# A change to a kernel

A Trainium2 kernel in Tile for eight cores. Each change is traced through the code before it is run; then its result is given, and at the end why.

## The inputs

From the reference program:

~~~python
kernel_name = 'mk_macaron_d1_jaxref_r4_5c4b86'
~~~

The reference program's inputs, by name, type and shape, before any split over the cores:

~~~text
L0_attn_x: bfloat16 [2, 2048, 256]
L0_attn_W_dq: bfloat16 [256, 64]
L0_attn_W_uq: bfloat16 [64, 256]
L0_attn_W_dkv: bfloat16 [256, 64]
L0_attn_W_uk: bfloat16 [64, 256]
L0_attn_W_uv: bfloat16 [64, 256]
L0_attn_W_o: bfloat16 [256, 256]
L0_ffn_wqkv: bfloat16 [2, 256, 1536]
L0_ffn_q_scale: bfloat16 [2, 64]
L0_ffn_k_scale: bfloat16 [2, 64]
L0_ffn_wo: bfloat16 [2, 512, 256]
L0_ffn_ln_g: bfloat16 [2, 256]
L0_ffn_ln_b: bfloat16 [2, 256]
L0_ffn_w1: bfloat16 [2, 256, 1364]
L0_ffn_b1: bfloat16 [2, 1364]
L0_ffn_w2: bfloat16 [2, 682, 256]
L0_ffn_b2: bfloat16 [2, 256]
~~~

## The kernel

This version passes the check below.

~~~python
import ml_dtypes
import numpy as np
import concourse.bass as bass
from concourse import mybir
A = mybir.ActivationFunctionType
O = mybir.AluOpType
X = mybir.AxisListType.X
F16 = mybir.dt.float16
F32 = mybir.dt.float32
BF = mybir.dt.bfloat16
GROUP = [list(range(8))]
T = 512
HALO = 128
NEG = -1.0e30
MSC = 64.0
def input_shard_spec():
    return {
        "L0_attn_x": ("core_a", ("core_b", "hbm"), None),
        "L0_attn_W_uq": (None, ("core_a", "core_b", "hbm")),
        "L0_attn_W_uk": (None, ("core_a", "core_b", "hbm")),
        "L0_attn_W_uv": (None, ("core_a", "core_b", "hbm")),
    }
def _tables():
    half = np.arange(32, dtype=np.float64) * 2
    inv = 1.0 / 10000.0 ** (half / 64)
    base = (half + 0.4 * 64) / (1.4 * 64)
    pos = np.arange(-HALO, T, dtype=np.float64)
    ang = pos[None] * inv[:, None]
    sc = base[:, None] ** ((pos[None] - 192) / 64)
    cq, sq = 8.0 * np.cos(ang) * sc, 8.0 * np.sin(ang) * sc
    ck, sk = np.cos(ang) / sc, np.sin(ang) / sc
    rep = lambda t: np.tile(t, (4, 1))
    rope = np.stack([rep(cq), rep(sq), rep(ck), rep(sk)], 1).astype(np.float32)
    eye = np.eye(128)
    kk, qq = np.arange(128)[:, None], np.arange(128)[None]
    tri = np.where(kk <= qq, 0.0, NEG)
    blk = np.kron(np.eye(4), np.ones((32, 32)))
    kbias = np.zeros((128, 1))
    kbias[16::32] = MSC
    mats = np.concatenate([m.astype(np.float64) for m in (eye, eye - 1 / 256, -np.ones((128, 128)) / 256, np.ones((128, 128)) / 256, blk, -eye / MSC, tri.T, tri, kbias)], 1)
    return rope.astype(np.float16), mats.astype(ml_dtypes.bfloat16)
class Net:
    def __init__(self, tc, ins, outs, P, PS):
        self.turns = {}
        self.pre = None
        self.tc, self.nc, self.ins, self.outs, self.P, self.PS = tc, tc.nc, ins, outs, P, PS
    def turn(self, key, n):
        c = self.turns.get(key, 0)
        self.turns[key] = c + 1
        return c % n
    def big(self, dt=F32, shape=None):
        t = f"big{self.turn('big', self.nbig)}"
        return self.PS.tile(shape or [128, 2, 512], dt, name=t, tag=t, bufs=1)
    def one(self, dt=F32, shape=None):
        t = f"one{self.turn('one', self.none)}"
        return self.PS.tile(shape or [128, 512], dt, name=t, tag=t, bufs=1)
    def tmp(self, shape, dt, tag, bufs=2):
        t = f"{tag}_{self.turn(tag, bufs)}"
        return self.P.tile(shape, dt, name=t, tag=t, bufs=1)
    def keep(self, shape, dt, name):
        return self.P.tile(shape, dt, name=name, tag=name, bufs=1)
    def warm(self, out, n):
        for _ in range(n):
            self.nc.tensor.matmul(out, self.eyeb, self.matb[:, 0:out.shape[-1]], start=True, stop=True, skip_group_check=True)
    def after(self, inst, prev, why):
        self.tc.add_manual_dep(inst.ins, prev.ins.name, mybir.DependencyInfo(mybir.DependencyClass.NoSync, mybir.DependencyReason.DATA), reason=why)
    def setup(self):
        nc, ins, keep = self.nc, self.ins, self.keep
        rope, mats = _tables()
        nc.scalar.preload_act_table_set("natural_log_exp_and_others")
        self.slot = (nc.gpsimd.partition_id() + 7) % 8
        xin = keep([128, 4, 256], BF, "xin")
        nc.sync.dma_start(out=xin[:], in_=ins["L0_attn_x"].rearrange("a (p t) d -> p (a t) d", p=128))
        self.xin = xin
        matb = keep([128, 1025], BF, "matb")
        mats_d = nc.inline_tensor(mats)
        nc.scalar.dma_start(out=matb[:], in_=mats_d[:, :])
        self.matb = matb
        mat = lambda i: matb[:, 128 * i:128 * i + 128]
        self.eyeb, self.cen, self.mcen, self.var1, self.blk, self.meye = [mat(i) for i in range(6)]
        self.triq, self.trik = mat(6), mat(7)
        self.tri2 = matb[:, None, 768:1024].rearrange("p a (b c) -> p a b c", b=2).to_broadcast([128, 2, 2, 128])
        self.raw, self.wqkv, self.wqk = [], [], []
        wsrc = [ins["L0_ffn_wqkv"][l].rearrange("(k p) f -> p k f", p=128) for l in range(2)]
        self.raw = [self.tmp([128, 2, 1024], BF, "raw", 2) for l in range(2)]
        self.wqkv = [keep([128, 2, 512], BF, f"wv{l}") for l in range(2)]
        nc.sync.dma_start(out=self.raw[0][:], in_=wsrc[0][:, :, 0:1024])
        rows = keep([48, 128], BF, "rows")
        nc.gpsimd.memset(rows[:], 0.0)
        for n, r in (("L0_ffn_q_scale", 0), ("L0_ffn_k_scale", 4)):
            nc.gpsimd.dma_start(out=rows[r:r + 4, :].rearrange("r (j d) -> r j d", j=4), in_=ins[n].rearrange("l (h d) -> (l h) d", h=2)[:, None, :].to_broadcast([4, 4, 32]))
        for n, r in (("L0_ffn_ln_g", 8), ("L0_ffn_ln_b", 12), ("L0_ffn_b2", 16)):
            nc.gpsimd.dma_start(out=rows[r:r + 4, :], in_=ins[n].rearrange("l (k p) -> (l k) p", p=128))
        b1d = ins["L0_ffn_b1"]
        for l in range(2):
            for g in range(2):
                nc.gpsimd.dma_start(out=rows[20 + 11 * l + 5 * g:25 + 11 * l + 5 * g, :], in_=b1d[l, 682 * g:682 * g + 640].rearrange("(c p) -> c p", p=128))
            nc.gpsimd.dma_start(out=rows[30 + 11 * l:31 + 11 * l, :].rearrange("r (g f) -> r g f", g=2)[:, :, 0:42], in_=b1d[l:l + 1, :].rearrange("l (g f) -> l g f", g=2)[:, :, 640:682])
        ropef = keep([128, 4, HALO + T], F16, "ropef")
        rope_d = nc.inline_tensor(rope)
        nc.scalar.dma_start(out=ropef[:], in_=rope_d[:, :, :])
        self.ropef = ropef
        cst = keep([128, 5], F32, "cst")
        flag_d = nc.inline_tensor(np.ascontiguousarray(np.broadcast_to(np.array([[0, 1], [1, 1], [1, 1], [1, 0], [0, 1], [1, 1], [1, 1], [1, 0]], np.float32)[:, None, :], (8, 128, 2))))
        pid = nc.scalar.partition_id()
        nc.scalar.dma_start(out=cst[:, 3:5], in_=flag_d[bass.ds(pid, 1), :, :].rearrange("a p f -> p (a f)"))
        nc.vector.memset(cst[:, 1:2], 1e-5)
        nc.vector.memset(cst[:, 2:3], 1e-30)
        self.kbias, self.eps, self.tiny, self.flag, self.next = [cst[:, i:i + 1] for i in range(5)]
        nc.scalar.dma_start(out=self.wqkv[0][:], in_=wsrc[0][:, :, 1024:1536])
        self.wo = [keep([128, 4, 256], BF, f"wo{l}") for l in range(2)]
        self.w2 = [keep([128, 6, 256], BF, f"w2{l}") for l in range(2)]
        self.w1, self.b1, self.w1b = [None, None], [None, None], [None, None]
        self.wqk, self.tab, self.tah = [None, None], [None, None], [None, None]
        self.load_ff(0, nc.sync)
        nc.sync.dma_start(out=self.raw[1][:], in_=wsrc[1][:, :, 0:1024])
        nc.scalar.dma_start(out=self.wqkv[1][:], in_=wsrc[1][:, :, 1024:1536])
        eye16 = keep([128, 128], F16, "eye16")
        nc.vector.tensor_copy(eye16[:], self.eyeb)
        self.eye16 = eye16[:]
        nc.vector.tensor_copy(cst[:, 0:1], matb[:, 1024:1025])
        self.x16 = keep([128, 2, 1 + HALO + T], F16, "x16")
        self.xm16 = keep([128, 2, 1 + T], F16, "xm16")
        self.r32 = keep([128, 2, T], F32, "r32")
        self.x32 = keep([128, 2, T], F32, "x32")
        self.QK = [keep([128, 2, 2, HALO + T], F16, f"QK{p}") for p in range(2)]
        self.vA = keep([128, 5, 8, 65], F16, "vA")
        nc.vector.memset(self.vA[:, 1:5, :, 64:65], 1.0)
        nc.vector.tensor_copy(self.vA[:, 0, :, 64:65], self.flag[:, None, :].to_broadcast([128, 8, 1]))
        self.hT = keep([128, 6, T], F16, "hT")
        nc.gpsimd.memset(self.hT[:, 5, :], 0.0)
        self.rls = keep([128, 16, 2, 4], F32, "rls")
        self.onesb = keep([128, 1], BF, "onesb")
        nc.vector.memset(self.onesb[:], 1.0)
        self.load_x()
        self.cols = keep([128, 48], F32, "cols")
        self.colb = keep([128, 48], BF, "colb")
        tp = self.one(BF, [128, 48])
        nc.tensor.transpose(tp[:], rows[:], self.eyeb[0:48, 0:48])
        nc.vector.tensor_copy(self.cols[:], tp[:])
        nc.vector.tensor_copy(self.colb[:], tp[:])
        self.b2 = lambda l, k: self.cols[:, 16 + 2 * l + k:17 + 2 * l + k]
        self.prep_qk(0)
    def prep_qk(self, l):
        nc, keep = self.nc, self.keep
        wp = keep([128, 2, 2, 2, 2, 128], BF, f"wqk{l}")
        for two in range(2):
            nc.vector.tensor_copy(wp[:].rearrange("p k w q t (h d) -> p (k w q) t h d", h=4)[:, :, two, :, :],
                                  self.raw[l][:].rearrange("p k (w h t d) -> p (k w) h t d", w=4, h=4, t=2)[:, :, :, two, :])
        eng = nc.vector
        tab = keep([128, 2, 2, 2, T], F16, f"tab{l}")
        tah = keep([128, 2, 2, HALO], F16, f"tah{l}")
        for t in range(2):
            for h in range(2):
                cq, ck = self.cols[:, 2 * l + h:2 * l + h + 1], self.cols[:, 4 + 2 * l + h:5 + 2 * l + h]
                eng.tensor_scalar(tab[:, t, h, 0, :], self.ropef[:, t, HALO:], cq, None, op0=O.mult)
                eng.tensor_scalar(tab[:, t, h, 1, :], self.ropef[:, 2 + t, HALO:], ck, None, op0=O.mult)
                eng.tensor_scalar(tah[:, t, h, :], self.ropef[:, 2 + t, 0:HALO], ck, None, op0=O.mult)
        self.wqk[l], self.tab[l], self.tah[l] = wp, tab, tah
    def load_ff(self, l, eng):
        nc, ins = self.nc, self.ins
        self.w1b[l] = self.tmp([128, 2, 1364], BF, "w1b", 1)
        eng.dma_start(out=self.w1b[l][:], in_=ins["L0_ffn_w1"][l].rearrange("(k p) f -> p k f", p=128))
        eng.dma_start(out=self.wo[l][:], in_=ins["L0_ffn_wo"][l].rearrange("(k p) f -> p k f", p=128))
        nc.gpsimd.memset(self.w2[l][:, 5, :], 0.0)
        eng.dma_start(out=self.w2[l][:, 0:5, :], in_=ins["L0_ffn_w2"][l, 0:640].rearrange("(k p) f -> p k f", p=128))
        eng.dma_start(out=self.w2[l][0:42, 5, :], in_=ins["L0_ffn_w2"][l, 640:682])
    def prep_ff(self, l):
        nc, keep, w1b = self.nc, self.keep, self.w1b[l]
        w1 = keep([128, 2, 11, 128], F16, f"w1s{l}")
        w1p = keep([128, 2, 128], BF, f"w1p{l}")
        nc.gpsimd.memset(w1p[:], 0.0)
        for g in range(2):
            nc.gpsimd.tensor_copy(w1p[:, :, 64 * g:64 * g + 42], w1b[:, :, 682 * g + 640:682 * g + 682])
        for k in range(2):
            lg = self.cols[:, 8 + 2 * l + k:9 + 2 * l + k]
            nc.vector.tensor_scalar(w1[:, k, 0:10, :].rearrange("p (g c) f -> p g (c f)", g=2), w1b[:, k, :].rearrange("p (g f) -> p g f", g=2)[:, :, 0:640], lg, None, op0=O.mult)
            nc.vector.tensor_scalar(w1[:, k, 10, :], w1p[:, k, :], lg, None, op0=O.mult)
        pb = self.one()
        for c in range(11):
            for k in range(2):
                if c < 10:
                    o = 128 * c if c < 5 else 682 + 128 * (c - 5)
                    lh = w1b[:, k, o:o + 128]
                else:
                    lh = w1p[:, k, :]
                nc.tensor.matmul(pb[:, c:c + 1], lh, self.colb[:, 12 + 2 * l + k:13 + 2 * l + k], start=(k == 0), stop=(k == 1))
        b1 = keep([128, 11], F32, f"b1{l}")
        nc.vector.tensor_tensor(b1[:], pb[:, 0:11], self.cols[:, 20 + 11 * l:31 + 11 * l], op=O.add)
        self.w1[l], self.b1[l] = w1, b1
    def load_mla(self):
        nc, ins, keep = self.nc, self.ins, self.keep
        wd = keep([128, 2, 128], BF, "wd")
        nc.sync.dma_start(out=wd[:, :, 0:64], in_=ins["L0_attn_W_dq"].rearrange("(k p) f -> p k f", p=128))
        nc.sync.dma_start(out=wd[:, :, 64:128], in_=ins["L0_attn_W_dkv"].rearrange("(k p) f -> p k f", p=128))
        wu = keep([128, 2, 64], BF, "wu")
        wuv = keep([128, 2, 32], BF, "wuv")
        nc.gpsimd.memset(wu[:], 0.0)
        nc.gpsimd.memset(wuv[:], 0.0)
        for h in range(2):
            nc.sync.dma_start(out=wu[0:64, h, 32 * h:32 * h + 16], in_=ins["L0_attn_W_uq"][:, 16 * h:16 * h + 16])
        nc.sync.dma_start(out=wu[64:128, 0, :].rearrange("p (h d) -> p h d", h=2)[:, :, 0:16], in_=ins["L0_attn_W_uk"].rearrange("p (h d) -> p h d", h=2))
        nc.sync.dma_start(out=wuv[64:128, :, 0:16], in_=ins["L0_attn_W_uv"].rearrange("p (h d) -> p h d", h=2))
        nc.gpsimd.tensor_scalar(wu[0:64], wu[0:64], 0.25, None, op0=O.mult)
        woA = keep([128, 2, 256], BF, "woA")
        nc.sync.dma_start(out=woA[:], in_=ins["L0_attn_W_o"].rearrange("(k p) f -> p k f", p=128))
        eye32 = keep([128, 128], F32, "eye32")
        nc.gpsimd.tensor_copy(eye32[:], self.eyeb)
        self.wd, self.wu, self.wuv, self.woA, self.eye32 = wd, wu, wuv, woA, eye32[:]
    def norm(self, src, w):
        nc = self.nc
        xc = self.big()[:, :, 0:w]
        for k in range(2):
            nc.tensor.matmul(xc[:, k, :], self.cen, src(k), start=True, stop=False)
            nc.tensor.matmul(xc[:, k, :], self.mcen, src(1 - k), start=False, stop=True)
        sq = self.tmp([128, 2, w], BF, "sq")
        nc.scalar.activation(sq[:], xc, A.Square)
        va = self.one(shape=[128, w])
        self.warm(va[:], 3)
        for k in range(2):
            nc.tensor.matmul(va[:], self.var1, sq[:, k, :], start=(k == 0), stop=(k == 1))
        rs = self.tmp([128, w], F32, "rs", 3)
        ln = nc.scalar.activation(rs[:], va[:], A.Ln, bias=self.eps)
        if self.pre is not None:
            self.after(ln, self.pre, "table set ahead of the norm")
        last = nc.scalar.activation(rs[:], rs[:], A.Exp, scale=-0.5)
        return xc, rs, last
    def normed(self, src, out, w):
        xc, rs, last = self.norm(src, w)
        self.nc.vector.tensor_tensor(out, xc, rs[:, None, :].to_broadcast([128, 2, w]), op=O.mult)
        return last
    def halo_exchange(self):
        nc, tc = self.nc, self.tc
        send = self.tmp([128, 2, 129], F16, "hsend")
        nc.vector.tensor_scalar(send[:], self.r32[:, :, T - 129:T], self.next, None, op0=O.mult)
        ev = self.tmp([128, 8, 2, 129], F16, "hev", 1)
        with tc.collective(replica_groups=GROUP, shared_outs=[ev[:]], sems=1) as cc:
            (recv,) = cc.sems
            cc.remote_dma_broadcast_einops(ev[:], send[:], remote_sem=recv, repeat="R p k f -> S p R k f")
            cc.wait_inc(recv, 16, acquire=[ev[:]])
        self.recv = nc.gpsimd.tensor_copy(self.x16[:, :, 0:129], ev[:, bass.ds(self.slot, 1), :, :].rearrange("p a k f -> p (a k) f"))
    def col_exchange(self):
        nc, tc = self.nc, self.tc
        send = self.tmp([128, 2], F16, "csend")
        nc.vector.tensor_scalar(send[:], self.r32[:, 1, T - 1:T].to_broadcast([128, 2]), self.next, None, op0=O.mult)
        ev = self.tmp([128, 8, 2], F16, "cev")
        with tc.collective(replica_groups=GROUP, shared_outs=[ev[:]], sems=1) as cc:
            (recv,) = cc.sems
            cc.remote_dma_broadcast_einops(ev[:], send[:], remote_sem=recv, repeat="R p f -> S p R f")
            cc.wait_inc(recv, 16, acquire=[ev[:]])
        nc.gpsimd.tensor_copy(self.xm16[:, 1, 0:1], ev[:, bass.ds(self.slot, 1), 0:1].rearrange("p a f -> p (a f)"))
    def rope(self, ps, w, cos, sin, dst):
        nc = self.nc
        raw = self.tmp([128, 2, w], F16, "rawqk", 3)
        nc.scalar.activation(raw[:], ps, A.Copy, scale=0.0625)
        sq = self.tmp([128, 2, w], BF, "sq")
        nc.vector.tensor_tensor(sq[:], raw[:], raw[:], op=O.mult)
        ss = self.one(shape=[128, w])
        self.warm(ss[:], 2)
        for h in range(2):
            nc.tensor.matmul(ss[:], self.blk, sq[:, h, :], start=(h == 0), stop=(h == 1))
        m1 = self.tmp([128, 2, w], F16, "m1", 1)
        m2 = self.tmp([128, 2, w], F16, "m2", 1)
        rot = self.tmp([128, 2, w], F16, "qn", 3)
        v = lambda t: t[:].rearrange("p h (g n) -> p h g n", g=2)
        nc.vector.tensor_tensor(v(m1), v(raw), cos, op=O.mult)
        nc.vector.tensor_tensor(v(m2), v(raw), sin, op=O.mult)
        nc.vector.tensor_tensor(rot[:, 0, :], m1[:, 0, :], m2[:, 1, :], op=O.subtract)
        nc.vector.tensor_tensor(rot[:, 1, :], m1[:, 1, :], m2[:, 0, :], op=O.add)
        rn = self.tmp([128, w], F32, "rs", 3)
        ln = nc.scalar.activation(rn[:], ss[:], A.Ln, bias=self.tiny)
        if self.pre is not None:
            self.after(ln, self.pre, "table set ahead of the norm")
        nc.scalar.activation(rn[:], rn[:], A.Exp, scale=-0.5)
        nc.vector.tensor_scalar(rn[:], rn[:], 16e12, None, op0=O.min)
        dst(v(rot), rn[:].rearrange("p (g n) -> p g n", g=2))
    def qk_w(self, l, which, p, half, k):
        return self.wqk[l][:, k, which, p, half, :]
    def xcols(self, k, lo, n):
        c = 129 + lo - k
        return self.x16[:, k, c:c + n]
    def proj(self, l, p, hf):
        nc, o = self.nc, 256 * hf
        ps = self.big()
        for h in range(2):
            for qk in range(2):
                for k in range(2):
                    nc.tensor.matmul(ps[:, h, 256 * qk:256 * qk + 256], self.qk_w(l, qk, p, h, k), self.xcols(k, o, 256), start=(k == 0), stop=(k == 1))
        tab = self.tab[l]
        def dst(rot, rn):
            if p == 0 or hf == 1:
                fin = nc.gpsimd.tensor_tensor(self.QK[p][:, :, :, HALO + o:HALO + o + 256], rot, rn[:, None, :, :].to_broadcast([128, 2, 2, 256]), op=O.mult)
                self.after(fin, self.recv, "the halo is needed sooner")
            else:
                for qk, eng in ((1, nc.vector), (0, nc.gpsimd)):
                    eng.tensor_tensor(self.QK[p][:, :, qk, HALO + o:HALO + o + 256], rot[:, :, qk], rn[:, qk:qk + 1, :].to_broadcast([128, 2, 256]), op=O.mult)
        self.rope(ps[:], 512, tab[:, 0, :, :, o:o + 256], tab[:, 1, :, :, o:o + 256], dst)
    def proj_halo(self, l):
        nc = self.nc
        ps = self.one(shape=[128, 2, 256])
        for h in range(2):
            for p in range(2):
                for k in range(2):
                    nc.tensor.matmul(ps[:, h, 128 * p:128 * p + 128], self.qk_w(l, 1, p, h, k), self.xcols(k, -HALO, HALO), start=(k == 0), stop=(k == 1))
        tah = self.tah[l]
        def dst(rot, rn):
            for p in range(2):
                nc.vector.tensor_tensor(self.QK[p][:, :, 1, 0:HALO], rot[:, :, p, :], rn[:, p:p + 1, :].to_broadcast([128, 2, HALO]), op=O.mult)
        bc = lambda t: tah[:, t, :, None, :].to_broadcast([128, 2, 2, HALO])
        self.rope(ps[:], 256, bc(0), bc(1), dst)
    def layer(self, l):
        nc = self.nc
        self.oT = self.tmp([128, 4, T], F16, "oT", 1)
        self.pr = {}
        self.proj(l, 0, 0)
        self.vproj(l, 2)
        self.proj(l, 1, 0)
        self.vproj(l, 1)
        self.proj_halo(l)
        self.scores(1, 0, 0, 8)
        self.scores(1, 0, 1)
        self.vproj(l, 0)
        self.scores(1, 1, 0, 4)
        self.scores(1, 1, 1)
        self.scores(0, 0, 0)
        self.mix(1, 0)
        self.scores(0, 0, 1)
        self.mix(1, 1)
        self.scores(0, 1, 0)
        self.scores(0, 1, 1)
        self.mix(0, 1)
        self.wo_part(l, 254, T)
        self.col_exchange()
        if self.w1[l] is None:
            self.prep_ff(l)
        if self.wqk[1] is None:
            self.prep_qk(1)
        self.mix(0, 0)
        tail, head = (255, T), (0, 255)
        h16, last = self.shifted(*tail)
        self.wo_part(l, 0, 254)
        self.feed(l, *tail, h16, last)
        h16, last = self.shifted(*head)
        self.feed_out(l, *tail)
        if l == 0:
            self.halo_exchange()
        self.feed(l, *head, h16, last)
        if l == 0:
            self.vproj(1, 4)
            self.proj(1, 0, 1)
        self.feed_out(l, *head)
        if l == 0:
            self.vproj(1, 3)
            self.proj(1, 1, 1)
        if l == 0 and self.w1[1] is None:
            self.load_ff(1, nc.sync)
            self.load_mla()
    def shifted(self, a, b):
        h16 = self.tmp([128, 2, b - a], F16, "h16")
        return h16, self.normed(lambda k: self.xm16[:, k, 1 - k + a:1 - k + b], h16[:], b - a)
    def wo_part(self, l, a, b):
        nc, n = self.nc, b - a
        wo = (self.big() if n > 256 else self.one(shape=[128, 2, 256]))[:, :, 0:n]
        for m in (1, 0):
            for k in range(4):
                nc.tensor.matmul(wo[:, m, :], self.wo[l][:, k, 128 * m:128 * m + 128], self.oT[:, k, a:b], start=(k == 0), stop=(k == 3))
        nc.vector.tensor_tensor(self.r32[:, :, a:b], wo, self.r32[:, :, a:b], op=O.add)
        nc.scalar.activation(self.xm16[:, :, 1 + a:1 + b], self.r32[:, :, a:b], A.Copy)
    def feed(self, l, a, b, h16, prev):
        nc, sl, b1, n = self.nc, slice(a, b), self.b1[l], b - a
        mm = lambda c, out: [nc.tensor.matmul(out, self.w1[l][:, k, c, :], h16[:, k, :], start=(k == 0), stop=(k == 1)) for k in range(2)]
        gelus = []
        for c in (10, 0, 1, 2, 3, 4):
            gg = self.tmp([128, 257], F16, "gg", 3)[:, 0:n]
            if c == 10:
                pa = self.one()[:, 0:n]
                self.warm(pa, 4)
                mm(10, pa)
                g = nc.scalar.activation(gg[0:42, :], pa[64:106, :], A.Gelu, bias=b1[64:106, 10:11])
                nc.vector.scalar_tensor_tensor(self.hT[0:42, 5, sl], pa[0:42, :], b1[0:42, 10:11], gg[0:42, :], op0=O.add, op1=O.mult)
            else:
                if c % 2:
                    pg, pa = self.one()[:, 0:n], self.one()[:, 0:n]
                else:
                    ps = self.big()[:, :, 0:n]
                    pg, pa = ps[:, 1, :], ps[:, 0, :]
                mm(5 + c, pg)
                mm(c, pa)
                g = nc.scalar.activation(gg, pg, A.Gelu, bias=b1[:, 5 + c:6 + c])
                nc.vector.scalar_tensor_tensor(self.hT[:, c, sl], pa, b1[:, c:c + 1], gg, op0=O.add, op1=O.mult)
            self.after(g, prev, "gelu after the other table set")
            gelus.append(g)
        pre = nc.scalar.preload_act_table_set("natural_log_exp_and_others")
        for g in gelus:
            self.after(pre, g, "table set after the last gelu")
        self.pre = pre
    def feed_out(self, l, a, b):
        nc, sl, n = self.nc, slice(a, b), b - a
        y = self.big()[:, :, 0:n]
        self.warm(y[:, 0, :], 2)
        for m in range(2):
            for k in range(6):
                nc.tensor.matmul(y[:, m, :], self.w2[l][:, k, 128 * m:128 * m + 128], self.hT[:, k, sl], start=(k == 0), stop=(k == 5))
            nc.vector.scalar_tensor_tensor(self.r32[:, m, sl], y[:, m, :], self.b2(l, m), self.r32[:, m, sl], op0=O.add, op1=O.add)
            if l == 0:
                nc.scalar.activation(self.own16()[:, m, sl], self.r32[:, m, sl], A.Copy)
        if l == 1:
            nc.vector.scalar_tensor_tensor(self.x32[:, :, sl], self.r32[:, :, sl], 0.5, self.x32[:, :, sl], op0=O.mult, op1=O.add)
    def vproj(self, l, t):
        nc = self.nc
        ps = self.one()
        for k in range(2):
            nc.tensor.matmul(ps[:], self.xcols(k, 128 * (t - 1), 128), self.wqkv[l][:, k, :], start=(k == 0), stop=(k == 1))
        nc.scalar.activation(self.vA[:, t, :, 0:64], ps[:].rearrange("p (h d) -> p h d", h=8), A.Copy)
    def scores(self, hf, p, jj, warm=0):
        nc, i0 = self.nc, 2 * hf
        s = self.big()
        if warm:
            self.warm(self.one()[:], warm)
        for j in range(2):
            nc.tensor.matmul(s[:, j, :].rearrange("p (a b c) -> p a b c", a=2, b=2), self.eyeb, self.tri2, start=True, stop=True, skip_group_check=True)
        for kt, i, c, n in ((i0, i0, 0, 128), (i0 + 1, i0, 128, 256), (i0 + 2, i0 + 1, 384, 128)):
            for h in range(2):
                for j in range(2):
                    r = slice(64 * jj + 32 * j, 64 * jj + 32 * j + 32)
                    nc.tensor.matmul(s[:, j, c:c + n], self.QK[p][r, h, 1, 128 * kt:128 * kt + 128],
                                     self.QK[p][r, h, 0, HALO + 128 * i:HALO + 128 * i + n], start=False, stop=True, skip_group_check=True)
        if self.safe:
            for j in range(2):
                for qi in range(2):
                    self.subtract_max(s, j, qi, slice(64 * jj + 32 * j, 64 * jj + 32 * j + 32), i0 + qi, p)
        pr = self.tmp([128, 4, 2, 128], BF, "probs", 7)
        nc.scalar.activation(pr[:].rearrange("p a b c -> p (a b c)"), s[:].rearrange("p a b -> p (a b)"), A.Exp)
        self.pr[hf, 2 * p + jj] = pr
    def subtract_max(self, s, j, qi, r, i, p):
        nc, QK = self.nc, self.QK[p]
        sq = self.one(shape=[128, 256])
        for kt in range(2):
            nc.tensor.matmul(sq[:, 128 * kt:128 * kt + 128], self.eyeb, self.triq if kt else self.trik, start=True, stop=True, skip_group_check=True)
        for h in range(2):
            nc.tensor.matmul(sq[:], QK[r, h, 0, HALO + 128 * i:HALO + 128 * i + 128], QK[r, h, 1, 128 * i:128 * i + 256], start=False, stop=True, skip_group_check=True)
        m = self.tmp([128, 1], F32, "lmax", 2)
        nc.vector.tensor_reduce(m[:], sq[:], axis=X, op=O.max)
        neg = self.tmp([128, 128], BF, "lneg", 2)
        nc.vector.tensor_scalar(neg[:], m[:].to_broadcast([128, 128]), -1.0, None, op0=O.mult)
        for kt in range(2):
            c = 256 * qi + 128 * kt
            nc.tensor.matmul(s[:, j, c:c + 128], neg[:], self.eyeb, start=False, stop=True, skip_group_check=True)
    def mix(self, hf, qi):
        nc, i = self.nc, 2 * hf + qi
        tp, ots = None, []
        for g in range(2):
            o = self.one()
            for h in range(4):
                pr = self.pr[hf, 2 * g + h // 2]
                for kt in range(2):
                    nc.tensor.matmul(o[:, 65 * h:65 * h + 65], pr[:, 2 * (h % 2) + qi, kt, :], self.vA[:, i + kt, 4 * g + h, :], start=(kt == 0), stop=(kt == 1))
            og = o[:, 0:260].rearrange("p (h d) -> p h d", h=4)
            rl = self.rls[:, self.nmix, g]
            nc.vector.reciprocal(rl, og[:, :, 64])
            ot = self.tmp([128, 4, 64], F16, "o16", 4)
            nc.vector.tensor_tensor(ot[:], og[:, :, 0:64], rl[:, :, None].to_broadcast([128, 4, 64]), op=O.mult)
            ots.append(ot)
        self.nmix += 1
        tp = self.one(F16, [128, 4, 128])
        for k in range(4):
            nc.tensor.transpose(tp[:, k, :], ots[k // 2][:].rearrange("p h d -> p (h d)")[:, 128 * (k % 2):128 * (k % 2) + 128], self.eye16)
        nc.vector.tensor_copy(self.oT[:, :, 128 * i:128 * i + 128], tp[:])
    def own16(self):
        return self.x16[:, :, 129:129 + T]
    def ffn(self):
        nc = self.nc
        t16 = self.tmp([128, 2, T], F16, "QT0", 1)
        nc.scalar.activation(t16[:], self.x32[:], A.Copy)
        for a, b in ((255, T), (0, 255)):
            sl, n = slice(a, b), b - a
            xc, rs, _ = self.norm(lambda k: t16[:, k, sl], n)
            nc.vector.tensor_tensor(self.r32[:, :, sl], xc, rs[:, None, :].to_broadcast([128, 2, n]), op=O.mult)
            nc.scalar.activation(self.own16()[:, :, sl], self.r32[:, :, sl], A.Copy)
            if b == T:
                self.halo_exchange()
        for p in range(2):
            self.vproj(0, 4 - p)
            self.proj(0, p, 1)
        for l in range(2):
            self.layer(l)
    def mla(self):
        nc, tc = self.nc, self.tc
        wide = self.tmp([128, 2, 8, 256], F16, "wide", 1)
        call = [wide[:, 0], wide[:, 1]]
        for hf in (1, 0):
            sl = slice(256 * hf, 256 * hf + 256)
            x1 = self.tmp([128, 2, 256], F16, "t16", 2)
            nc.scalar.activation(x1[:], self.x32[:, :, sl], A.Copy)
            y = self.tmp([128, 2, 256], F16, "h16")
            self.normed(lambda k: x1[:, k, :], y[:], 256)
            cp = self.one(shape=[128, 256])
            for k in range(2):
                nc.tensor.matmul(cp[:], self.wd[:, k, :], y[:, k, :], start=(k == 0), stop=(k == 1))
            c16 = self.tmp([128, 256], F16, "c16")
            nc.scalar.activation(c16[:], cp[:], A.Copy)
            with tc.collective(replica_groups=GROUP, shared_outs=[call[hf]], sems=1) as cc:
                (recv,) = cc.sems
                cc.remote_dma_broadcast_einops(call[hf], c16[:], remote_sem=recv, repeat="R p f -> S p R f")
                cc.wait_inc(recv, 16, acquire=[call[hf]])
        self.QT = QT = [self.tmp([128, 2048], F16, "QT0", 1), self.tmp([128, 2048], F16, "oT", 1)]
        self.KT = KT = self.keep([128, 2048], F16, "KT")
        self.VT = VT = self.keep([128, 2, 16, 64], BF, "VT")
        wuv = self.wuv[:].rearrange("p h d -> p (h d)")
        for hf in (1, 0):
            for qb in range(4):
                sl = slice(512 * qb + 256 * hf, 512 * qb + 256 * hf + 256)
                qs = self.big()
                for b in range(2):
                    src = call[hf][:, 4 * b + qb, :]
                    nc.tensor.matmul(qs[64 * b:64 * b + 64, 1, 0:256], self.wu[64:128, 0, :], src[64:128], start=True, stop=True, skip_group_check=True)
                    for h in range(2):
                        nc.tensor.matmul(qs[64 * b:64 * b + 64, 0, 256 * h:256 * h + 256], self.wu[0:64, h, :], src[0:64], start=True, stop=True, skip_group_check=True)
                nc.scalar.activation(KT[:, sl], qs[:, 1, 0:256], A.Identity, bias=self.kbias)
                nc.vector.tensor_copy(QT[0][:, sl], qs[:, 0, 0:256])
                nc.scalar.activation(QT[1][:, sl], qs[:, 0, 256:512], A.Copy)
            for b in range(2):
                pv = self.one()
                for n in range(8):
                    nc.tensor.matmul(pv[:, 64 * n:64 * n + 64], call[hf][64:128, 4 * b + n // 2, 128 * (n % 2):128 * (n % 2) + 128], wuv[64:128, :], start=True, stop=True, skip_group_check=True)
                nc.vector.tensor_copy(VT[:, b].rearrange("p (q h t) d -> p h q t d", q=4, h=2)[:, hf], pv[:].rearrange("p (q t d) -> p q t d", q=4, t=2))
        nc.gpsimd.memset(VT[:].rearrange("p b t (h d) -> p (b t h) d", h=2)[:, :, 16:17], 1.0)
        self.mp = [self.keep([128, 2, 4, 32], BF, f"mp{i}") for i in range(4)]
        for t in self.mp:
            nc.gpsimd.memset(t[:], 0.0)
        self.osend = osend = self.keep([128, 8, 4, 32], F16, "osend")
        work = []
        order = [1, 3, 5, 7, 6, 4, 2, 0]
        self.accd = self.PS.tile([128, 512], F32, name="acc", tag="acc", bufs=1)
        self.p1 = None
        for t in range(9):
            p1 = self.mla_max(order[t], t) if t < 8 else []
            p2 = self.mla_out(order[t - 1]) if t else []
            n = max(len(p1), len(p2))
            for i in range(n):
                for lst in (p2, p1):
                    for f in lst[len(lst) * i // n:len(lst) * (i + 1) // n]:
                        f()
        orecv = self.tmp([128, 4, 256], F16, "m1", 1)
        od = self.tmp([128, 8, 4, 32], F16, "m2", 1)
        with tc.collective(replica_groups=GROUP, shared_outs=[od[:]], sems=1) as cc:
            (recv,) = cc.sems
            cc.remote_dma_broadcast_einops(od[:], osend[:], remote_sem=recv, rearrange="R p S t d -> S p R t d")
            cc.wait_inc(recv, 16, acquire=[od[:]])
        nc.vector.tensor_copy(orecv[:].rearrange("p t (r d) -> p r t d", r=8), od[:])
        oT = self.tmp([128, 2, T], F16, "QT0", 1)
        for k in range(2):
            tp = self.one(F16, [128, 512])
            for t in range(4):
                nc.tensor.transpose(tp[:, 128 * t:128 * t + 128], orecv[:, t, 128 * k:128 * k + 128], self.eye16)
            nc.scalar.activation(oT[:, k, :], tp[:], A.Copy)
        ps = self.big()
        for m in range(2):
            for k in range(2):
                nc.tensor.matmul(ps[:, m, :], self.woA[:, k, 128 * m:128 * m + 128], oT[:, k, :], start=(k == 0), stop=(k == 1))
        nc.vector.tensor_tensor(self.x32[:], ps[:], self.x32[:], op=O.add)
    def mla_max(self, qb, turn):
        nc, QT, KT = self.nc, self.QT, self.KT
        steps = []
        for i in (2 * qb, 2 * qb + 1):
            nkb = i // 4 + 1
            mx = self.tmp([128, 4, 4], F32, "mx", 3)
            mp = self.mp[2 * (turn % 2) + i % 2]
            def scores(kb, g2, i=i, nkb=nkb, mx=mx):
                w = 512 if kb < nkb - 1 else 128 * (i % 4 + 1)
                s = [self.one(), self.one()]
                for j in range(2):
                    r = slice(64 * j, 64 * j + 64)
                    self.p1 = nc.tensor.matmul(s[j][:, 0:w], QT[g2][r, 128 * i:128 * i + 128], KT[r, 512 * kb:512 * kb + w], start=True, stop=True, skip_group_check=True)
                if kb == nkb - 1:
                    for j in range(2):
                        self.p1 = nc.tensor.matmul(s[j][:, w - 128:w], self.eyeb, self.triq, start=False, stop=True, skip_group_check=True)
                for _ in range(4 if turn == 0 else 1):
                    d = nc.tensor.matmul(self.accd[:, 256:512], self.eyeb, self.matb[:, 0:256], start=False, stop=True, skip_group_check=True)
                    self.after(d, self.p1, "keeps the PE clock up")
                for j in range(2):
                    nc.vector.tensor_reduce(mx[:, 2 * g2 + j, kb:kb + 1], s[j][:, 0:w], axis=X, op=O.max)
            def fold(nkb=nkb, mx=mx, mp=mp):
                for h in range(2):
                    nc.vector.tensor_reduce(mp[:, h, h::2, 16:17], mx[:, 2 * h:2 * h + 2, 0:nkb], axis=X, op=O.max)
            steps += [lambda kb=kb, g2=g2, f=scores: f(kb, g2) for kb in range(nkb) for g2 in range(2)]
            steps.append(fold)
        def augment():
            q = slice(256 * qb, 256 * qb + 256)
            for h in range(2):
                qa = self.one(shape=[128, 256])
                nc.tensor.matmul(qa[:], self.eye16, QT[h][:, q], start=True, stop=True, skip_group_check=True)
                for t in range(2):
                    nc.tensor.matmul(qa[:, 128 * t:128 * t + 128], self.mp[2 * (turn % 2) + t][:, h].rearrange("p a b -> p (a b)"), self.meye, start=False, stop=True, skip_group_check=True)
                nc.scalar.activation(QT[h][:, q], qa[:], A.Copy)
        steps.append(augment)
        return steps
    def mla_out(self, qb):
        nc, QT, KT, VT = self.nc, self.QT, self.KT, self.VT
        last = qb
        state = {}
        def probs(m, g2):
            s = self.big()
            w = 512 if m < last else 384
            for kk in range(2):
                kt = 2 * m + kk
                lo = 0 if m < last or kk == 0 else 128
                for j in range(2):
                    r = slice(64 * j, 64 * j + 64)
                    mm = nc.tensor.matmul(s[:, j, 256 * kk:256 * kk + 256 - lo], KT[r, 128 * kt:128 * kt + 128], QT[g2][r, 256 * qb + lo:256 * qb + 256], start=True, stop=True, skip_group_check=True)
                    self.after(mm, self.p1, "not ahead of the maxima")
                if m == last:
                    for j in range(2):
                        nc.tensor.matmul(s[:, j, 256 * kk:256 * kk + 128], self.eyeb, self.trik, start=False, stop=True, skip_group_check=True)
            pr = self.tmp([128, 2, 512], BF, "probs", 7)
            nc.scalar.activation(pr[:, :, 0:w], s[:, :, 0:w], A.Exp)
            state[m, g2] = pr
        def values(m, g2):
            ov = self.accd[:, 0:256]
            pr = state[m, g2]
            for kk in range(2):
                kt = 2 * m + kk
                lo = 0 if m < last or kk == 0 else 128
                for j in range(2):
                    g = 2 * j + g2
                    nc.tensor.matmul(ov[32 * g:32 * g + 32, lo:256], VT[:, j, kt, 32 * g2:32 * g2 + 32], pr[:, j, 256 * kk:256 * kk + 256 - lo], start=(kt == 0), stop=True, skip_group_check=True)
        def finish():
            of = self.tmp([128, 256], F32, "of", 1)
            nc.scalar.activation(of[:], self.accd[:, 0:256], A.Copy)
            tp = self.one(shape=[128, 2, 4, 32])
            for t in range(2):
                nc.tensor.transpose(tp[:, t, :, :].rearrange("p g d -> p (g d)"), of[:, 128 * t:128 * t + 128], self.eye32)
            rl = self.tmp([128, 2, 4], F32, "rl2")
            nc.vector.reciprocal(rl[:], tp[:, :, :, 16])
            qb2, t0 = qb // 2, 2 * (qb % 2)
            for b in range(2):
                dst = self.osend[:, 4 * b + qb2, t0:t0 + 2, :].rearrange("p t (h d) -> p t h d", h=2)
                nc.vector.tensor_tensor(dst, tp[:, :, 2 * b:2 * b + 2, 0:16], rl[:, :, 2 * b:2 * b + 2, None].to_broadcast([128, 2, 2, 16]), op=O.mult)
        units = [(m, g2) for m in range(last + 1) for g2 in range(2)]
        steps = []
        for n in range(0, len(units), 2):
            steps += [lambda u=u: probs(*u) for u in units[n:n + 2]]
            if n:
                steps.append(lambda us=units[n - 2:n]: [values(*u) for u in us])
        steps.append(lambda: [values(*u) for u in units[-2:]])
        steps.append(finish)
        return steps
    def finish(self):
        nc, tc = self.nc, self.tc
        zt = self.tmp([128, 1026], BF, "zt", 1)
        z = self.tmp([128, 2, T], BF, "m2", 1)
        nc.scalar.activation(z[:], self.x32[:], A.Copy)
        if not self.safe:
            lim = self.tmp([128, 4], F32, "lim", 1)
            allr = self.rls[:].rearrange("p n a b -> p (n a b)")
            nc.vector.tensor_reduce(lim[:, 0:1], allr, axis=X, op=O.max)
            nc.vector.tensor_reduce(lim[:, 1:2], allr, axis=X, op=O.min)
            nc.vector.tensor_scalar(lim[:, 2:3], lim[:, 0:1], 2.0 ** 64, None, op0=O.is_gt)
            nc.vector.tensor_scalar(lim[:, 3:4], lim[:, 1:2], 2.0 ** -100, None, op0=O.is_lt)
            nc.vector.tensor_copy(zt[:, 1024:1026], lim[:, 2:4])
        else:
            nc.vector.memset(zt[:, 1024:1026], 0.0)
        for t in range(4):
            tp = self.one(BF, [128, 256])
            for k in range(2):
                nc.tensor.transpose(tp[:, 128 * k:128 * k + 128], z[:, k, t::4], self.eyeb)
            nc.vector.tensor_copy(zt[:, 256 * t:256 * t + 256], tp[:])
        every = self.tmp([128, 8, 1026], BF, "wide", 1)
        with tc.collective(replica_groups=GROUP, shared_outs=[every[:]], sems=1) as cc:
            (recv,) = cc.sems
            cc.remote_dma_broadcast_einops(every[:], zt[:], remote_sem=recv, repeat="R p f -> S p R f")
            cc.wait_inc(recv, 16, acquire=[every[:]])
        nc.sync.dma_start(out=self.outs[0].rearrange("a (s p t) d -> p (a s) (t d)", p=128, t=4), in_=every[:, :, 0:1024])
        if not self.safe:
            bad = self.tmp([128, 1], BF, "bad", 1)
            nc.vector.tensor_reduce(bad[:], every[:, :, 1024:1026], axis=mybir.AxisListType.XY, op=O.max)
            tot = self.one(shape=[128, 1])
            nc.tensor.matmul(tot[0:1, :], bad[:], self.onesb[:, 0:1], start=True, stop=True)
            self.verdict = self.tmp([1, 1], mybir.dt.int32, "verdict", 1)
            nc.vector.tensor_copy(self.verdict[:], tot[0:1, :])
    def load_x(self):
        nc = self.nc
        tp = self.big(BF, [128, 2, 512])
        for t in range(4):
            for k in range(2):
                nc.tensor.transpose(tp[:, k, 128 * t:128 * t + 128], self.xin[:, t, 128 * k:128 * k + 128], self.eyeb)
        nc.vector.tensor_copy(self.x32[:].rearrange("p k (n t) -> p k t n", t=4), tp[:].rearrange("p k (t n) -> p k t n", t=4))
def kernel(tc, ins, outs):
    with tc.sbuf_pool(name="sb", bufs=1) as P:
        n = Net(tc, ins, outs, P, None)
        def stage(name, nbig, none, *fs):
            with tc.psum_pool(name=name, bufs=1) as PS:
                n.PS, n.nbig, n.none = PS, nbig, none
                for f in fs:
                    f()
        def again():
            n.safe, n.nmix = True, 0
            stage("ps3", 2, 4, n.load_x, n.ffn)
            stage("ps4", 2, 3, n.mla)
            stage("ps5", 2, 4, n.ffn, n.finish)
        n.safe, n.nmix = False, 0
        stage("ps0", 2, 4, n.setup, n.ffn)
        stage("ps1", 2, 3, n.mla)
        stage("ps2", 2, 4, n.ffn, n.finish)
        unsafe = tc.nc.values_load(n.verdict[:], min_val=0, max_val=128)
        with tc.If(unsafe > 0):
            again()
~~~

## The check

Each version is built for the chip and then run in the instruction-level simulator with its race detector on. The run must end, and the outputs must be finite and agree with the reference within bounds. A version can fail by a data race, a semaphore race, a deadlock, NaN or inf, wrong values, a read of memory that it has not written, or a refusal by the build. The simulator fills memory that was never written with NaN and refuses most reads of bytes that still belong to an earlier tile. Tile gives a tile its slot at its first write; tiles of one tag take their slots in the order in which the code first writes them, while other ready work may be reordered; a deadlock over slots is found when the kernel is built.

## Change 1, to the kernel above

~~~diff
--- before.py
+++ after.py
@@ -468,17 +468,18 @@
         nc.vector.tensor_copy(self.oT[:, :, 128 * i:128 * i + 128], tp[:])
     def own16(self):
         return self.x16[:, :, 129:129 + T]
-    def ffn(self):
-        nc = self.nc
-        t16 = self.tmp([128, 2, T], F16, "QT0", 1)
-        nc.scalar.activation(t16[:], self.x32[:], A.Copy)
-        for a, b in ((255, T), (0, 255)):
-            sl, n = slice(a, b), b - a
-            xc, rs, _ = self.norm(lambda k: t16[:, k, sl], n)
-            nc.vector.tensor_tensor(self.r32[:, :, sl], xc, rs[:, None, :].to_broadcast([128, 2, n]), op=O.mult)
-            nc.scalar.activation(self.own16()[:, :, sl], self.r32[:, :, sl], A.Copy)
-            if b == T:
-                self.halo_exchange()
+    def ffn_norm(self, hf):
+        nc, sl = self.nc, slice(256 * hf, 256 * hf + 256)
+        t16 = self.tmp([128, 2, 256], F16, "t16", 2)
+        nc.scalar.activation(t16[:], self.x32[:, :, sl], A.Copy)
+        xc, rs, _ = self.norm(lambda k: t16[:, k, :], 256)
+        nc.vector.tensor_tensor(self.r32[:, :, sl], xc, rs[:, None, :].to_broadcast([128, 2, 256]), op=O.mult)
+        nc.scalar.activation(self.own16()[:, :, sl], self.r32[:, :, sl], A.Copy)
+        if hf == 1:
+            self.halo_exchange()
+    def ffn(self, halves=(0,)):
+        for hf in halves:
+            self.ffn_norm(hf)
         for p in range(2):
             self.vproj(0, 4 - p)
             self.proj(0, p, 1)
@@ -507,58 +508,85 @@
         self.KT = KT = self.keep([128, 2048], F16, "KT")
         self.VT = VT = self.keep([128, 2, 16, 64], BF, "VT")
         wuv = self.wuv[:].rearrange("p h d -> p (h d)")
-        for hf in (1, 0):
-            for qb in range(4):
-                sl = slice(512 * qb + 256 * hf, 512 * qb + 256 * hf + 256)
-                qs = self.big()
-                for b in range(2):
-                    src = call[hf][:, 4 * b + qb, :]
-                    nc.tensor.matmul(qs[64 * b:64 * b + 64, 1, 0:256], self.wu[64:128, 0, :], src[64:128], start=True, stop=True, skip_group_check=True)
-                    for h in range(2):
-                        nc.tensor.matmul(qs[64 * b:64 * b + 64, 0, 256 * h:256 * h + 256], self.wu[0:64, h, :], src[0:64], start=True, stop=True, skip_group_check=True)
-                nc.scalar.activation(KT[:, sl], qs[:, 1, 0:256], A.Identity, bias=self.kbias)
-                nc.vector.tensor_copy(QT[0][:, sl], qs[:, 0, 0:256])
-                nc.scalar.activation(QT[1][:, sl], qs[:, 0, 256:512], A.Copy)
+        def qk_round(qb, hf):
+            sl = slice(512 * qb + 256 * hf, 512 * qb + 256 * hf + 256)
+            qs = self.big()
             for b in range(2):
-                pv = self.one()
-                for n in range(8):
-                    nc.tensor.matmul(pv[:, 64 * n:64 * n + 64], call[hf][64:128, 4 * b + n // 2, 128 * (n % 2):128 * (n % 2) + 128], wuv[64:128, :], start=True, stop=True, skip_group_check=True)
-                nc.vector.tensor_copy(VT[:, b].rearrange("p (q h t) d -> p h q t d", q=4, h=2)[:, hf], pv[:].rearrange("p (q t d) -> p q t d", q=4, t=2))
-        nc.gpsimd.memset(VT[:].rearrange("p b t (h d) -> p (b t h) d", h=2)[:, :, 16:17], 1.0)
+                src = call[hf][:, 4 * b + qb, :]
+                nc.tensor.matmul(qs[64 * b:64 * b + 64, 1, 0:256], self.wu[64:128, 0, :], src[64:128], start=True, stop=True, skip_group_check=True)
+                for h in range(2):
+                    nc.tensor.matmul(qs[64 * b:64 * b + 64, 0, 256 * h:256 * h + 256], self.wu[0:64, h, :], src[0:64], start=True, stop=True, skip_group_check=True)
+            nc.scalar.activation(KT[:, sl], qs[:, 1, 0:256], A.Identity, bias=self.kbias)
+            nc.vector.tensor_copy(QT[0][:, sl], qs[:, 0, 0:256])
+            nc.scalar.activation(QT[1][:, sl], qs[:, 0, 256:512], A.Copy)
+        def v_round(hf, b):
+            pv = self.one()
+            for n in range(8):
+                nc.tensor.matmul(pv[:, 64 * n:64 * n + 64], call[hf][64:128, 4 * b + n // 2, 128 * (n % 2):128 * (n % 2) + 128], wuv[64:128, :], start=True, stop=True, skip_group_check=True)
+            nc.scalar.activation(VT[:, b].rearrange("p (q h t) d -> p h q t d", q=4, h=2)[:, hf], pv[:].rearrange("p (q t d) -> p q t d", q=4, t=2), A.Copy)
         self.mp = [self.keep([128, 2, 4, 32], BF, f"mp{i}") for i in range(4)]
         for t in self.mp:
             nc.gpsimd.memset(t[:], 0.0)
-        self.osend = osend = self.keep([128, 8, 4, 32], F16, "osend")
-        work = []
-        order = [1, 3, 5, 7, 6, 4, 2, 0]
+        self.osend = osend = self.keep([128, 2, 8, 2, 32], F16, "osend")
+        od = self.tmp([128, 2, 8, 2, 32], F16, "m2", 1)
         self.accd = self.PS.tile([128, 512], F32, name="acc", tag="acc", bufs=1)
         self.p1 = None
+        def exchange(hf):
+            with tc.collective(replica_groups=GROUP, shared_outs=[od[:, hf]], sems=1) as cc:
+                (recv,) = cc.sems
+                cc.remote_dma_broadcast_einops(od[:, hf], osend[:, hf], remote_sem=recv, rearrange="R p S t d -> S p R t d")
+                cc.wait_inc(recv, 16, acquire=[od[:, hf]])
+        def project(hf):
+            sl = slice(256 * hf, 256 * hf + 256)
+            orecv = self.tmp([128, 2, 256], F16, "m1", 1)
+            nc.vector.tensor_copy(orecv[:].rearrange("p t (r d) -> p r t d", r=8), od[:, hf])
+            tp = self.one(F16, [128, 2, 256])
+            for k in range(2):
+                for t in range(2):
+                    nc.tensor.transpose(tp[:, k, 128 * t:128 * t + 128], orecv[:, t, 128 * k:128 * k + 128], self.eye16)
+            oT = self.tmp([128, 2, 256], F16, "t16", 2)
+            nc.scalar.activation(oT[:], tp[:], A.Copy)
+            ps = self.one(shape=[128, 2, 256])
+            for m in range(2):
+                for k in range(2):
+                    nc.tensor.matmul(ps[:, m, :], self.woA[:, k, 128 * m:128 * m + 128], oT[:, k, :], start=(k == 0), stop=(k == 1))
+            nc.vector.tensor_tensor(self.x32[:, :, sl], ps[:], self.x32[:, :, sl], op=O.add)
+        def weave(*lists):
+            n = max(len(x) for x in lists)
+            for i in range(n):
+                for x in lists:
+                    for f in x[len(x) * i // n:len(x) * (i + 1) // n]:
+                        f()
+        order = [1, 3, 5, 7, 6, 4, 2, 0]
+        qk_round(0, 1)
+        qk_round(0, 0)
+        qk_round(1, 1)
+        qk_round(1, 0)
+        rest = [lambda hf=hf, b=b: v_round(hf, b) for hf in (1, 0) for b in range(2)] + [lambda qb=qb, hf=hf: qk_round(qb, hf) for qb in (2, 3) for hf in (1, 0)]
+        aug, fin = {}, {}
         for t in range(9):
-            p1 = self.mla_max(order[t], t) if t < 8 else []
-            p2 = self.mla_out(order[t - 1]) if t else []
-            n = max(len(p1), len(p2))
-            for i in range(n):
-                for lst in (p2, p1):
-                    for f in lst[len(lst) * i // n:len(lst) * (i + 1) // n]:
-                        f()
-        orecv = self.tmp([128, 4, 256], F16, "m1", 1)
-        od = self.tmp([128, 8, 4, 32], F16, "m2", 1)
-        with tc.collective(replica_groups=GROUP, shared_outs=[od[:]], sems=1) as cc:
-            (recv,) = cc.sems
-            cc.remote_dma_broadcast_einops(od[:], osend[:], remote_sem=recv, rearrange="R p S t d -> S p R t d")
-            cc.wait_inc(recv, 16, acquire=[od[:]])
-        nc.vector.tensor_copy(orecv[:].rearrange("p t (r d) -> p r t d", r=8), od[:])
-        oT = self.tmp([128, 2, T], F16, "QT0", 1)
-        for k in range(2):
-            tp = self.one(F16, [128, 512])
-            for t in range(4):
-                nc.tensor.transpose(tp[:, 128 * t:128 * t + 128], orecv[:, t, 128 * k:128 * k + 128], self.eye16)
-            nc.scalar.activation(oT[:, k, :], tp[:], A.Copy)
-        ps = self.big()
-        for m in range(2):
-            for k in range(2):
-                nc.tensor.matmul(ps[:, m, :], self.woA[:, k, 128 * m:128 * m + 128], oT[:, k, :], start=(k == 0), stop=(k == 1))
-        nc.vector.tensor_tensor(self.x32[:], ps[:], self.x32[:], op=O.add)
+            p1, p2 = [], rest
+            if t < 8:
+                p1, aug[t] = self.mla_max(order[t], t)
+            if t:
+                for f in p1[:2]:
+                    f()
+                p1 = p1[2:]
+                aug[t - 1]()
+                if t > 1:
+                    fin[t - 2]()
+                p2, fin[t - 1] = self.mla_out(order[t - 1])
+            else:
+                nc.gpsimd.memset(VT[:].rearrange("p b t (h d) -> p (b t h) d", h=2)[:, :, 16:17], 1.0)
+            if t == 6:
+                exchange(1)
+            weave(p2, p1)
+            if t == 6:
+                project(1)
+                self.ffn_norm(1)
+        fin[7]()
+        exchange(0)
+        project(0)
     def mla_max(self, qb, turn):
         nc, QT, KT = self.nc, self.QT, self.KT
         steps = []
@@ -593,8 +621,7 @@
                 for t in range(2):
                     nc.tensor.matmul(qa[:, 128 * t:128 * t + 128], self.mp[2 * (turn % 2) + t][:, h].rearrange("p a b -> p (a b)"), self.meye, start=False, stop=True, skip_group_check=True)
                 nc.scalar.activation(QT[h][:, q], qa[:], A.Copy)
-        steps.append(augment)
-        return steps
+        return steps, augment
     def mla_out(self, qb):
         nc, QT, KT, VT = self.nc, self.QT, self.KT, self.VT
         last = qb
@@ -632,9 +659,8 @@
                 nc.tensor.transpose(tp[:, t, :, :].rearrange("p g d -> p (g d)"), of[:, 128 * t:128 * t + 128], self.eye32)
             rl = self.tmp([128, 2, 4], F32, "rl2")
             nc.vector.reciprocal(rl[:], tp[:, :, :, 16])
-            qb2, t0 = qb // 2, 2 * (qb % 2)
             for b in range(2):
-                dst = self.osend[:, 4 * b + qb2, t0:t0 + 2, :].rearrange("p t (h d) -> p t h d", h=2)
+                dst = self.osend[:, qb % 2, 4 * b + qb // 2, :, :].rearrange("p t (h d) -> p t h d", h=2)
                 nc.vector.tensor_tensor(dst, tp[:, :, 2 * b:2 * b + 2, 0:16], rl[:, :, 2 * b:2 * b + 2, None].to_broadcast([128, 2, 2, 16]), op=O.mult)
         units = [(m, g2) for m in range(last + 1) for g2 in range(2)]
         steps = []
@@ -643,8 +669,7 @@
             if n:
                 steps.append(lambda us=units[n - 2:n]: [values(*u) for u in us])
         steps.append(lambda: [values(*u) for u in units[-2:]])
-        steps.append(finish)
-        return steps
+        return steps, finish
     def finish(self):
         nc, tc = self.nc, self.tc
         zt = self.tmp([128, 1026], BF, "zt", 1)
@@ -695,11 +720,11 @@
                     f()
         def again():
             n.safe, n.nmix = True, 0
-            stage("ps3", 2, 4, n.load_x, n.ffn)
+            stage("ps3", 2, 4, n.load_x, lambda: n.ffn((1, 0)))
             stage("ps4", 2, 3, n.mla)
             stage("ps5", 2, 4, n.ffn, n.finish)
         n.safe, n.nmix = False, 0
-        stage("ps0", 2, 4, n.setup, n.ffn)
+        stage("ps0", 2, 4, n.setup, lambda: n.ffn((1, 0)))
         stage("ps1", 2, 3, n.mla)
         stage("ps2", 2, 4, n.ffn, n.finish)
         unsafe = tc.nc.values_load(n.verdict[:], min_val=0, max_val=128)
~~~

### Trace

1. The hunks, in the diff's order.
 - `ffn` splits into `ffn_norm(hf)` on 256 columns, with tag `t16` (2 slots) in place of `QT0`. It writes `r32` and `x16`, and half 1 also runs `halo_exchange`.
 - `mla` turns the K/Q and V loops into `qk_round` and `v_round`. The V copy moves from VectorE to ScalarE.
 - The ones `memset` of `VT` moves from after the rounds into the `else` branch of the `t` loop.
 - `osend` and `od` become `[128, 2, 8, 2, 32]`, and the exchange and projection run per half.
 - `mla_max` returns `augment` apart, and `mla_out` returns `finish` apart.
 - The `osend` destination index changes to match.
 - The stages: `ps0` and `ps3` call `ffn((1, 0))`; `ps2` and `ps5` call `ffn` with half 0 only.

2. `ffn_norm`, first trip with hf=1: `sl` is 256:512 and `t16` is [128,2,256]. `xc` is `big()[:, :, 0:256]`, and `va` is a [128,256] tile from `one`. The halo sends `r32[:, :, 383:512]`. Does half 1 cover that? 383 is at least 256, so every byte was written by the multiply just before. Half 0 then writes 0:256, and together they cover 0:512. The old split at 255 was local to this loop; `layer` keeps its own. This closes.

3. PSUM in `ps1`: two `big` tiles take 4 banks, three `one` tiles take 3, and `acc` takes 1, so 8 of 8. `project` uses `one(F16, [128,2,256])`, 1 KiB, and `one(shape=[128,2,256])`, 2 KiB, each within one bank. The two groups of `ps[:, m, :]` run one after the other: m=1 opens after m=0 has stopped, so the bits cleared by its `start` cost no partial sum. This closes.

4. Do the rounds come before their readers? Before the loop, `qk_round` runs for qb 0 and 1 in both halves, so `QT` and `KT` columns 0:1024 exist. Turn 0 has order 1, so i=2,3 and `KT` 0:512. Turn 1 has order 3, so i=6,7 and columns up to 1024. Turn 2 has order 5 and needs columns up to 1536, which `rest` wrote in turn 0's weave. `rest` holds 4 V rounds and 4 QK rounds, and `weave` runs all 8 because its slices run from 0 to `len(x)`. This closes.

5. Augment order: at turn t, two score steps run, then `aug[t-1]()`, then `mla_out(order[t-1])`. `aug[t-1]` rewrites `QT` columns of block `order[t-1]` and reads `mp[2*((t-1)%2)+..]`. The folds of turn t write the other pair. The early score steps of turn t read `QT` of block `order[t]`, a different block. For every t, `augment` precedes the probabilities that use it. This closes.

6. Deferred `finish`: `fin[t-2]()` is traced before the steps of `mla_out(order[t-1])` run, so `accd[:, 0:256]` is read before its next group starts at `kt == 0`. At t=8 `fin[6]` runs, and `fin[7]()` follows the loop. All eight run once. This closes.

7. `exchange(1)` at t=6: is `osend[:, 1]` full? `fin[3]`, which is order 7, ran at t=5, and orders 1, 3 and 5 ran earlier. `fin[4]`, order 6, writes half 0. The destination index `[qb % 2, 4 * b + qb // 2]` gives slots 0 to 7 over four odd qb and two b. `exchange(0)` follows order 0. All bytes are written. `project(1)` reads `od[:, 1]`, updates `x32` 256:512, and `ffn_norm(1)` reads that after it. This closes.

8. `v_round` on ScalarE reads PSUM in fp32 and writes SBUF in bf16, which is legal there. Its output pattern has partition plus q, t and d, four dimensions at most. The GpSimd memset touches SBUF only. These close.

9. The ones column. `VT` is [128, 2, 16, 64]; the memset writes `[:, :, 16:17]` of each 32, that is columns 16 and 48. Who writes those bytes, and when? The passing code runs the memset after every V copy. Now at t=0 the `else` branch issues `nc.gpsimd.memset(VT[:]..., 1.0)`, and only then does `weave(p2, p1)` call the lambdas of `rest`. Their creation earlier as a list executes nothing.

10. Does `v_round` leave columns 16 and 48 alone? Its output is `VT[:, b]...[:, hf]` with d whole, 64 columns, fed by `pv` viewed as `p (q t d)`. Each `pv` block comes from `wuv[64:128, :]`, which was memset to 0.0 and loaded only in `wuv[64:128, :, 0:16]`. Columns 16:32 and 48:64 are therefore 0, and the product is exactly 0. The four V rounds (hf 1 and 0, b 0 and 1) cover all 16 tiles of both b. The write-after-write order follows the traced order, so the zeros land last.

11. Does another line restore the ones? No other write to `VT` is printed. `values` then takes `VT[:, j, kt, 32*g2:32*g2+32]` as the stationary operand, so row 32g+16 of `accd` is the sum of 0 times each probability, which is 0. The unused `accd[:, 256:512]` columns do not feed it.

12. In `finish` of the first block, `tp[:, :, :, 16]` is 0 and `nc.vector.reciprocal(rl[:], ...)` gives inf. The multiply by `rl` gives inf, or NaN where a value is 0. `osend`, `od`, `x32` and the outputs carry it. This happens on every core in the first `mla`, whatever the schedule.

13. Could something stop the run sooner? Slots: `od` in `m2` and `orecv` in `m1` are first written after the ropes of `ps0` are done, and the layers of `ps2` take these tags after `project(0)`. `wide` is last read by `rest`. The manual edges in `mla_max` and `mla_out` point at the latest traced `p1`, always earlier in the trace. No cycle, refusal or unordered access shows.

14. Weighing: the new half exchange, the early norm and the deferred `finish` close. The moved memset does not: the softmax denominator is overwritten with zeros on every schedule, and its reciprocal is infinite. The forecast is inf or NaN on the way to the output, first seen at the reciprocal in `mla_out`'s `finish`.

Verdict before the run: it produces NaN or inf (chance of passing: 3 in 100).

### Result

The version produced NaN or inf.

~~~text
concourse.bass_interp.WorkerFailure: Worker process crashed during simulation: 1 (exit code 1), 2 (exit code 1), 3 (exit code 1), 4 (exit code 1), 5 (exit code 1), 6 (exit code 1), 7 (exit code 1), 8 (exit code 1)
Worker 1 raised bass_rust.NonfiniteError: rl2_0_2083 has 8192 nonfinite elements, 100%
(The other workers' errors are in this exception's `raised`, and on stderr.)
~~~

## Trying a fix

Steps 9 to 12 hold: the ones columns of `VT` are set before the V rounds overwrite them with 0, so the reciprocal has only infinite results. That is `rl2_0_2083`, 100% nonfinite, on workers 1 to 8. The count of 8192 is not derived from the printed shape.

~~~diff
--- before.py
+++ after.py
@@ -577,9 +577,9 @@
                     fin[t - 2]()
                 p2, fin[t - 1] = self.mla_out(order[t - 1])
-            else:
-                nc.gpsimd.memset(VT[:].rearrange("p b t (h d) -> p (b t h) d", h=2)[:, :, 16:17], 1.0)
             if t == 6:
                 exchange(1)
             weave(p2, p1)
+            if t == 0:
+                nc.gpsimd.memset(VT[:].rearrange("p b t (h d) -> p (b t h) d", h=2)[:, :, 16:17], 1.0)
             if t == 6:
                 project(1)
~~~

At `t == 0` the weave runs all four `v_round` calls, so the memset becomes the last writer of columns 16 and 48. The first `values` comes at `t == 1`, so the order of writes and reads is copies, ones, matmuls. No tile or PSUM bank is added. The remaining risk is a fault hidden until now in the half exchange, the early `ffn_norm(1)` or the deferred `finish`; their ranges, slots and order close in the code. Chance of passing: 90 in 100.

The patched version passed the check.

The run passes with only the memset moved, so its place in the trace was the fault, and no second fault shows in the simulator; the patched version was not run on a chip. The patch cures the fault: the denominators are sums of probabilities again. It gives up only the memset's place ahead of the V rounds, while the weave, the half exchanges and the deferred `finish` stay. One statement ahead of the patch goes too far: the message names `rl2_0_2083` for worker 1 alone, and for workers 2 to 8 it prints only that they crashed. That they met the same fault follows from the code, which is the same on every core.

## Why change 1 failed

The rule is this: Tile keeps overlapping writes to one tile in the order traced, and that order is set where a lambda is called, not where it is created. The last write stands. Before the change the rounds were plain loops traced in full ahead of the memset, so their zeros in the ones columns were always overwritten before `values` read them.

On a chip the same ordered writes leave zero denominators, so the attention result is ruined there too: the printed code shows harm, not merely an objection of the checker (not run).

The trace in hindsight. The forecast was right, and by the true cause. Steps 9 to 12 decided it, and they hold. The nonfinite values were reported at the reciprocal's output, as step 14 forecast, and nothing stopped the run sooner, as step 13 held. The patched version changes only the memset's place and passes, which in the simulator supports the closures of steps 2 to 8: half exchanges, early norm, deferred `finish` and `augment`. Nothing rested on left-out lines.

To carry over. When copies that write whole rows are turned into deferred lambdas, find where each is called, and check that a memset of constant columns inside those rows is still traced after the last copy and before the first reader.
